# A change to a kernel

A Trainium2 kernel in raw Bass. Each change is traced through the code before it is run; then its result is given, and at the end why.

## The inputs

The reference program's inputs, by name, type and shape:

~~~text
L0_attn_x: float32 [1, 1024, 256]
L0_attn_wq: float32 [256, 256]
L0_attn_wk: float32 [256, 256]
L0_attn_wv: float32 [256, 256]
L0_attn_wo: float32 [256, 256]
L0_ffn_gate_weight: float32 [64, 256]
L0_ffn_w_gate: float32 [64, 256, 96]
L0_ffn_w_up: float32 [64, 256, 96]
L0_ffn_w_down: float32 [64, 96, 256]
~~~

## The kernel

This version passes the check below. Parts that the changes do not touch are left out, as marked.

~~~python
from contextlib import ExitStack
import concourse.bass as bass
from concourse import mybir
F32 = mybir.dt.float32
F32R = mybir.dt.float32r
BF16 = mybir.dt.bfloat16
I32 = mybir.dt.int32
U32 = mybir.dt.uint32
ALU = mybir.AluOpType
ACT = mybir.ActivationFunctionType
AX = mybir.AxisListType
P = 128
N = 1024
D = 256
NT = N // P
DC = D // P
H = 16
DK = D // H
HG = 4
G = H // HG
VW = 32
VC = 20
E = 64
K = 8
I = 96
W_ROW = DC * 2 * I
# ... lines 27 to 29 left out
EG = 4
NG = E // EG
XR = 272
ID, SLOT_AT = D, D + K
XROWS = N * K + 2 * P
SPILL_UNITS = 2 * P
# ... lines 36 to 39 left out
GBUFS = 4
# ... lines 41 to 44 left out
BOUNDED = "the table is made of experts clamped to E - 1"
B_BANKS, PV_BANK, A_BANKS = (0, 1, 2), 3, (5, 6, 7)
RING, GU_BANKS, EXTRA_BANK = (0, 1, 2), (5, 3), 7
# ... lines 48 to 56 stand in the diff
def a_units(i):
    if i < CT:
        low, width = [], (i + 1) * P
    else:
# ... lines 61 to 106 stand in the diff
                    here += units
    return at
def ring_order():
# ... lines 110 to 115 left out
def build(nc, x, cos, sin, w_in, w_out, w_gu, w_down, out):
    ctx = ExitStack()
    with ctx:
        def sb(name, shape, dt=F32):
            return ctx.enter_context(nc.sbuf_tensor(name, shape, dt))
        def sem(name):
            return ctx.enter_context(nc.semaphore(name))
# ... lines 123 to 129 left out
        x_sb = sb("x_sb", [P, NT, D])
        rows_sb = sb("rows", [P, 2 * (EG + 1) * XR + EG * D])
        rows = rows_sb[:, 0:NT * XR].rearrange("p (t d) -> p t d", d=XR)
        w_out_sb = sb("w_out_sb", [P, DC, D])
        ident = sb("ident", [P, P])
        ones = sb("ones", [P, P])
        ident_b = sb("ident_b", [P, P], BF16)
        ones_b = sb("ones_b", [P, P], BF16)
        zero_b = sb("zero_b", [P, P], BF16)
        before_b = sb("before_b", [P, P], BF16)
        base_b = sb("base_b", [P, P], BF16)
        mask_kq = sb("mask_kq", [P, P], BF16)
        fill_b = sb("fill_b", [P, 512], BF16)
# ... lines 143 to 149 left out
        v_aug = sb("v_aug", [P, NT, H, VC])
# ... lines 151 to 154 left out
        att_raw = sb("att_raw", [P, N])
        rec = sb("rec", [P, 4, HG])
        att = sb("att", [P, NT, D])
# ... lines 158 to 166 left out
        w_rank = sb("w_rank", [P, NT, K])
# ... lines 168 to 180 left out
        dst = sb("dst", [P, 4, EG + 1], I32)
        n_i = sb("n_i", [P, 2, E], I32)
        n_e = sb("n_e", [P, E])
        vectors = sb("vectors", [P, 4, E])
        columns = sb("columns", [P, 4])
        unit_at = sb("unit_at", [P, SPILL_UNITS])
# ... lines 187 to 197 stand in the diff
        attT = rows_sb[:, N:2 * N]
        front = ExitStack()
        def front_sb(name, shape, dt=F32):
            return front.enter_context(nc.sbuf_tensor(name, shape, dt))
        cos_sb = front_sb("cos_sb", [P, NT, DK])
        sin_sb = front_sb("sin_sb", [P, NT, DK])
        w_in_sb = front_sb("w_in_sb", [P, DC, WIN])
        xnT = front_sb("xnT", [P, DC, N])
        rope_c = front_sb("rope_c", [P, 2, 2 * D])
# ... lines 207 to 218 stand in the diff
        slot1 = [second.enter_context(nc.sbuf_tensor(name, [P, 2, HG, HALF], F32R)) for name in ("qz1", "kz1")]
        second.close()
        work = sb("work", [P, 2 * 2 * HG * HALF])
# ... lines 222 to 234 left out
        gathered = [work[:, b * K * D:(b + 1) * K * D].rearrange("p (k d) -> p k d", d=D) for b in range(GBUFS)]
# ... lines 236 to 240 left out
        qz = [slot0[0], slot1[0], slot2[0]]
        kz = [slot0[1], slot1[1], slot2[1]]
        ps = ctx.enter_context(nc.psum_tensor("ps", [P, 8, 512], F32))
# ... lines 244 to 252 left out
        s_clear = [sem(f"spare_rows_set{b}") for b in range(SLOTS)]
# ... lines 254 to 269 left out
        s_staged = [[sem(f"heads_staged{b}{c}") for c in range(2)] for b in range(SLOTS)]
        s_ap = sem("a_unit_made")
        s_ad = sem("a_unit_used")
        s_mx = sem("maxima_ready")
        s_neg = sem("negmax_ready")
        s_negd = [[sem(f"negmax_placed{b}{c}") for c in range(2)] for b in range(SLOTS)]
        s_bp = sem("scores_made")
        s_be = sem("probs_ready")
        s_pv = sem("pv_done")
        s_acc = sem("att_out")
        s_att = sem("att_normalised")
        s_aT = sem("att_transposed")
        s_aTe = sem("attT_ready")
        s_op = sem("out_projected")
        s_res = sem("residual_ready")
# ... lines 285 to 302 left out
        s_table = sem("spill_table")
# ... lines 304 to 329 left out
        s_ssc = sem("spill_results_scattered")
        s_sbeg = sem("spill_scatter_begun")
        s_srank = sem("spill_ranks")
# ... lines 333 to 338 stand in the diff
        SPILL_LOADS = 16 * 3 * EG
        CLEARS = (4, 4, 2)
        a_at = attention_order()
        a_order = [unit for units in a_at.values() for unit in units]
        a_no = {unit: n for n, unit in enumerate(a_order)}
        a_before = sum(len(units) for (g, _, _), units in a_at.items() if g < BEFORE_EXPERTS)
        neg_order = [unit[1:] for unit in a_order if unit[0] == "neg"]
        negs_before = sum(unit[0] == "neg" for unit in a_order[:a_before])
        assert len(neg_order) <= negs_before + 2
        ring = ring_order()
# ... lines 349 to 359 stand in the diff
        def ring_bank(kind, n, p):
            return ps[:, RING[ring_no[(kind, n, p)] % len(RING)], :]
        def wait_ring(eng, kind, n, p):
            turn = ring_no[(kind, n, p)] - len(RING)
            if turn >= 0:
                was, m, q = ring[turn]
# ... lines 366 to 379 left out
        def _(sp):
            xv = x.rearrange("(t p) d -> t p d", p=P)
            w_in_rows = w_in.rearrange("(c p) n -> p c n", p=P)
            for t in range(NT):
                sp.dma_start(x_sb[:, t, :], xv[t]).then_inc(s_x[t], 16)
# ... lines 385 to 387 left out
            sp.dma_start(w_out_sb[:, :, :], w_out.rearrange("(c p) n -> p c n", p=P)).then_inc(s_wload, 16)
# ... lines 389 to 393 left out
            def stage(g, c):
                n = slice(c * HALF, (c + 1) * HALF)
                f = D + g * HG * DK
                sp.wait_ge(s_clear[g % SLOTS], CLEARS[g % SLOTS])
                parts = qk_parts[f:f + HG * DK, :, n]
                for r, step, src in ((0, 1, parts), (32, 2, parts[:, 1:2]), (33, 2, parts[:, 0:1])):
                    sp.dma_start(kz[g % SLOTS][r:r // 32 * 32 + 32:step, c, :, :].bitcast(F32),
                                 src.rearrange("(j f) w n -> (f w) j n", j=HG)).then_inc(s_staged[g % SLOTS][c], 16)
                f = g * HG * DK
                for r in (0, 32):
                    sp.dma_start(qz[g % SLOTS][r:r + 2 * DK, c, :, :].bitcast(F32),
                                 qk_parts[f:f + HG * DK, :, n].rearrange("(j f) w n -> (f w) j n", j=HG),
                                 ).then_inc(s_staged[g % SLOTS][c], 16)
            def place_negmax(g, c):
                sp.wait_ge(s_neg, neg_order.index((g, c)) + 1)
                for r, src in ((96, neg_hi), (97, neg_lo)):
                    sp.dma_start(qz[g % SLOTS][r:r + 1, c, :, :].bitcast(F32).rearrange("o h (i q) -> o (h i) q", q=P),
                                 src[:, g % 2, c, :].bitcast(F32)).then_inc(s_negd[g % SLOTS][c], 16)
            for m in range(NT // 2):
                store_parts(m)
                if m == 1:
                    for b in range(2):
                        sp.wait_ge(s_parts[b], 32)
                    stage(0, 0)
# ... lines 418 to 425 stand in the diff
                sp.dma_start(wdn[n % 2][0:I, :], w_down[n].rearrange("i e d -> i (e d)")).then_inc(s_wd[n % 2], 16)
            def registers(table, top):
                _, v = nc.values_load_multi_w_load_instructions(
# ... lines 429 to 431 left out
            def load_rows(n):
                b = n % 2
                at = registers(first_i[0:1, n * EG:(n + 1) * EG], N * K)
                for e in range(EG):
                    sp.dma_start(xe[b][:, e, :], xd[bass.ds(at[e], P), :]).then_inc(s_xm[b], 16)
                for e in range(EG):
                    sp.dma_start(xe[b][e * EXTRA:(e + 1) * EXTRA, EG, :],
# ... lines 439 to 466 stand in the diff
                    n, i = (nc.s_assert_within(v[3 * e + a], 0, top, skip_runtime_bounds_check_because=BOUNDED)
                            for a, top in ((0, NG - 1), (1, EG - 1)))
                    sp.dma_start(wgu[0][:, e * W_ROW:(e + 1) * W_ROW],
                                 w_gu[bass.ds(n, 1), :, bass.ds(i, 1), :].rearrange("a p b w -> (a p) (b w)"),
                                 ).then_inc(s_spill, 16)
                    sp.dma_start(wdn[0][0:I, e * D:(e + 1) * D],
# ... lines 473 to 476 left out
            for n in range(NG):
# ... lines 478 to 495 left out
                if n == NG - 2:
                    sp.wait_ge(s_table, 2)
# ... lines 498 to 507 left out
            for t in range(NT):
                if t >= GBUFS:
                    if t % 2 == 0 and negs_before + t // 2 - 2 < len(neg_order):
                        place_negmax(*neg_order[negs_before + t // 2 - 2])
                    sp.wait_ge(s_sum, t - GBUFS + 1)
                sp.dma_start(gathered[t % GBUFS],
# ... lines 514 to 521 stand in the diff
        def _(pool):
            chained = [0]
            def link(ins):
                chained[0] += 1
                ins.then_inc(s_pchain, 1)
                pool.wait_ge(s_pchain, chained[0])
# ... lines 528 to 532 left out
            def spare_keys(b, w):
                pool.memset(token_half(kz[b], w, 0).bitcast(F32), 1.0).then_inc(s_clear[b], 1)
            spare_keys(0, 0)
            for n, (lo, hi) in enumerate(zip(LN_BATCHES, LN_BATCHES[1:])):
                pool.wait_ge(s_var, hi)
                pool.tensor_tensor(rstd[:, lo:hi], var_eps[:, lo:hi], minus_half[:, lo:hi], ALU.pow).then_inc(s_rstd, 1)
# ... lines 539 to 541 left out
            def constants(n):
                if n == 0:
# ... lines 544 to 547 left out
                    pool.memset(zero_b[:, :], 0.0).then_inc(s_const, 1)
# ... lines 549 to 561 left out
                if n == 3:
                    pool.memset(fill_b[:, :], 0.0).then_inc(s_const, 1)
# ... lines 564 to 575 left out
                if n == 5:
                    pool.memset(v_aug[:, :, :, DK:DK + 1], 1.0).then_inc(s_const, 1)
            def add_choices(t):
                pool.wait_ge(s_chosen, t)
                pool.wait_ge(s_before, t)
                pool.tensor_tensor(chosen_before[:, t, :], chosen_before[:, t - 1, :], chosen[:, t - 1, :],
                                   ALU.add).then_inc(s_before, 1)
# ... lines 583 to 614 left out
            def spill_group(s):
                pool.wait_ge(s_sye, s + 1)
                pool.sem_inc(s_sbeg, 1)
                scatter(yx_sb[0], dst[:, 0, EG:EG + 1], s_ssc)
            spill_group(0)
            pool.wait_ge(s_table, 2)
# ... lines 621 to 623 left out
        def _(act):
# ... lines 625 to 631 left out
            def spare_queries(b, w):
                act.activation(token_half(qz[b], w).rearrange("p (a n) -> p a n", n=512), zeros(64, P, HG),
                               ACT.Copy).then_inc(s_clear[b], 1)
            spare_queries(0, 0)
            spare_queries(0, 1)
            def xT_out(t):
                act.wait_ge(s_xT, t + 1)
                act.activation(xnT[:, :, t * P:(t + 1) * P],
                               ps[:, t % 2, 0:DC * P].rearrange("p (c n) -> p c n", n=P), ACT.Copy).then_inc(s_xTe, 1)
            def v_out(t):
# ... lines 642 to 644 left out
                act.activation(v_aug[:, t, :, 0:DK], bank[:, 0:D].rearrange("p (h c) -> p h c", c=DK),
                               ACT.Copy).then_inc(s_vlog, 1)
            def hi_out(t):
# ... lines 648 to 651 left out
                act.activation(part_hi[:, m % 2, :, t % 2 * P:(t % 2 + 1) * P],
                               ps[:, 6 + t % 2, :].rearrange("p (b n) -> p b n", n=P), ACT.Copy).then_inc(s_hi, 1)
# ... lines 654 to 664 left out
                act.wait_ge(s_parts[b], 64)
            for w in range(2):
                act.activation(token_half(qz[2], w).rearrange("p (a n) -> p a n", n=512), zeros(64, P, HG), ACT.Copy)
# ... lines 668 to 688 stand in the diff
                               scale=0.5).then_inc(s_th, 1)
            def xT_pair(n):
# ... lines 691 to 693 left out
                act.activation(xT[n % 2][:, 0:2, :, 0:P],
                               ring_bank("x", n, 0).rearrange("p (e c n) -> p e c n", e=2, c=DC),
                               ACT.Copy).then_inc(s_Xe[0], 1)
# ... lines 697 to 706 left out
            def spare_result(n):
                act.wait_ge(s_dnx, n + 1)
                act.activation(yx_sb[n % 2], ps[:, EXTRA_BANK, D:2 * D], ACT.Copy).then_inc(s_yxe, 1)
            def spill_group(s):
                act.wait_ge(s_sgu, s + 1)
                act.activation(spill_th, ps[0:I, GU_BANKS[0], 0:2 * EG * EXTRA].rearrange("p (e w n) -> p e w n", e=EG, w=2)
                               [:, :, 0, :], ACT.Tanh, scale=0.5).then_inc(s_sth, 1)
# ... lines 714 to 719 left out
                act.activation(yx_sb[0], ps[:, EXTRA_BANK, D:2 * D], ACT.Copy).then_inc(s_sye, 1)
            def experts():
                xT_pair(0)
                for n in range(NG):
                    if n == 1:
                        act.wait_ge(s_d, 1)
                        act.activation(logits[:, :, :], logits[:, :, :], ACT.Exp).then_inc(s_e, 1)
# ... lines 727 to 734 left out
                act.wait_ge(s_table, 2)
                more = load_more(act)
# ... lines 737 to 753 stand in the diff
                pe.wait_ge(s_xn, t + 1)
                if t >= 2:
                    pe.wait_ge(s_xTe, t - 1)
                for c in range(DC):
                    last = pe.transpose(ps[:, t % 2, c * P:(c + 1) * P], rows[:, t, c * P:(c + 1) * P], ident[:, :])
# ... lines 759 to 808 left out
            def a_free(unit):
                n = a_no[unit]
                if n >= len(A_BANKS):
                    pe.wait_ge(s_ad, n - len(A_BANKS) + 1)
                return a_bank(unit)
# ... lines 814 to 820 stand in the diff
                for n, j in enumerate(heads):
                    last = pe.matmul(bank[:, n * width:(n + 1) * width], head_rows(qz, g, j, i, 96),
                                     kz[g % SLOTS][0:96, lo // HALF, j, 0:width], start=True, stop=True,
                                     skip_group_check=True)
                    if diagonal:
                        last = pe.matmul(bank[:, (n + 1) * width - P:(n + 1) * width], mask_kq[:, :], ident_b[:, :],
                                         start=False, stop=True, skip_group_check=True)
                last.then_inc(s_ap, 1)
            def neg_transpose(g, c):
                bank = a_free(("neg", g, c))
                if c == 1:
                    pe.wait_ge(s_mx, g + 1)
                else:
# ... lines 834 to 874 stand in the diff
                last.then_inc(s_ap, 1)
            def spread_columns(q):
                bank = a_free(("table", q))
                pe.wait_ge(s_ones, 1)
# ... lines 879 to 892 stand in the diff
                    pe.wait_ge(s_xm[n % 2], 16 * EG * (n // 2 + 1))
                wait_ring(pe, "x", n, p)
# ... lines 895 to 938 left out
            def spill_group(s):
# ... lines 940 to 950 left out
                for e in range(EG):
                    for w in range(2):
                        at_bank = (2 * e + w) * EXTRA
                        for c in range(DC):
                            at = e * W_ROW + (2 * c + w) * I
                            last = pe.matmul(ps[0:I, GU_BANKS[0], at_bank:at_bank + EXTRA], wgu[0][:, at:at + I],
                                             xT[0][:, e, c, P:CAP], start=(c == 0), stop=(c == DC - 1),
                                             skip_group_check=True)
                last.then_inc(s_sgu, 1)
                pe.wait_ge(s_sh, s + 1)
                for e in range(EG):
                    last = pe.matmul(ps[EXTRA * e:EXTRA * (e + 1), EXTRA_BANK, D:2 * D], spill_h[:, e, :],
                                     wdn[0][0:I, e * D:(e + 1) * D], start=True, stop=True, skip_group_check=True)
                last.then_inc(s_sdn, 1)
            def experts():
                pe.wait_ge(s_ad, a_before)
# ... lines 967 to 973 stand in the diff
                    if n + 1 < NG:
                        transpose_pair(n + 1, 0)
# ... lines 976 to 983 left out
                pe.wait_ge(s_table, 2)
                more = load_more(pe)
                loop_groups(pe, more, spill_group)
# ... lines 987 to 1024 stand in the diff
        def _(dve):
            chained = [0]
            def link(ins):
                chained[0] += 1
                ins.then_inc(s_vchain, 1)
                dve.wait_ge(s_vchain, chained[0])
            def measure(t):
# ... lines 1032 to 1034 left out
                dve.tensor_scalar(var_eps[:, t:t + 1], moments[:, t, 1:2], EPS, None, ALU.add).then_inc(s_var, 1)
            def normalise(t):
                dve.wait_ge(s_rstd, sum(t >= border for border in LN_BATCHES))
                dve.tensor_scalar(rows[:, t, 0:D], x_sb[:, t, :], moments[:, t, 0:1], rstd[:, t:t + 1],
                                  ALU.subtract, ALU.mult).then_inc(s_xn, 1)
            def rotate(t):
# ... lines 1041 to 1047 left out
                dve.tensor_tensor(rope_c[:, t % 2, :].rearrange("p (h c) -> p h c", c=DK), qk, table(cos_sb),
                                  ALU.mult).then_inc(s_rope, 1)
                for odd in range(2):
                    dve.tensor_tensor(rope_s[:, t % 2, :].rearrange("p (h c) -> p h c", c=DK)[:, :, odd::2],
                                      qk[:, :, 1 - odd::2], table(sin_sb)[:, :, odd::2], ALU.mult).then_inc(s_rope, 1)
            def lo_out(t):
# ... lines 1054 to 1057 left out
                here = slice(t % 2 * P, (t % 2 + 1) * P)
                dve.tensor_tensor(part_lo[:, m % 2, :, here], ps[:, 6 + t % 2, :].rearrange("p (b n) -> p b n", n=P),
                                  part_hi[:, m % 2, :, here].bitcast(F32), ALU.subtract).then_inc(s_lo, 1)
# ... lines 1061 to 1126 left out
            def drops():
# ... lines 1128 to 1143 left out
            def spill_counts():
# ... lines 1145 to 1159 left out
            def spill_units():
# ... lines 1161 to 1168 left out
            def tables(q):
                dve.wait_ge(s_ap, a_no[("table", q)] + 1)
                bank = a_bank(("table", q))
                n = SPILL_UNITS
                if q == 0:
# ... lines 1174 to 1181 left out
                    dve.tensor_tensor(table_gi[0:1, :, 2], bank[0:1, n:2 * n], unit_at[0:1, :], ALU.add).then_inc(s_table, 1)
                else:
# ... lines 1184 to 1188 left out
                    dve.sem_inc(s_table, 1)
                dve.wait_ge(s_table, q + 1)
                dve.sem_inc(s_ad, 1)
            def use_max(g, i, u):
                unit = ("max", g, i, u)
                heads, _, width, diagonal = a_units(i)[u]
                bank = a_bank(unit)[:, 0:len(heads) * width].rearrange("p (h n) -> p h n", n=width)
                here = slice(heads[0], heads[-1] + 1)
                dve.wait_ge(s_ap, a_no[unit] + 1)
                best = mx[:, g % 2, i // CT, here, i % CT] if diagonal else mx_low[:, g % 2, here, i % CT]
                dve.tensor_reduce(best, bank, AX.X, ALU.max).then_inc(s_ad, 1)
                if i == CT and u == len(a_units(i)) - 1:
                    dve.wait_ge(s_ad, a_no[unit] + 1)
                    dve.tensor_tensor(mx[:, g % 2, 1, :, :], mx[:, g % 2, 1, :, :], mx_low[:, g % 2, :, :],
                                      ALU.max).then_inc(s_mx, 1)
            def use_neg(g, c):
                unit = ("neg", g, c)
                dve.wait_ge(s_ap, a_no[unit] + 1)
                if g >= 2:
                    dve.wait_ge(s_negd[g - 2][c], 32)
                bank = a_bank(unit)[0:HG * CT, 0:P]
                link(dve.tensor_scalar(neg_hi[:, g % 2, c, :], bank, -1.0, None, ALU.mult))
                dve.scalar_tensor_tensor(neg_lo[:, g % 2, c, :], bank, -1.0, neg_hi[:, g % 2, c, :].bitcast(F32),
                                         ALU.mult, ALU.subtract).then_inc(s_neg, 1)
                dve.wait_ge(s_neg, neg_order.index((g, c)) + 1)
                dve.sem_inc(s_ad, 1)
            def use_post(g, q):
                unit = ("post", g, q)
                dve.wait_ge(s_ap, a_no[unit] + 1)
                bank = a_bank(unit).rearrange("p (t h c) -> p t h c", h=HG, c=VW)
                link(dve.reciprocal(rec[:, :, :].rearrange("p t (h a) -> p t h a", a=1), bank[:, :, :, DK:DK + 1]))
                dve.tensor_tensor(
                    att[:, 4 * q:4 * q + 4, g * HG * DK:(g + 1) * HG * DK].rearrange("p t (h c) -> p t h c", c=DK),
                    bank[:, :, :, 0:DK],
                    rec[:, :, :].rearrange("p t (h a) -> p t h a", a=1).to_broadcast([P, 4, HG, DK]),
# ... lines 1224 to 1238 stand in the diff
                if n >= 1:
                    dve.wait_ge(s_dn, 2 * n + p - 1)
                    dve.wait_ge(s_dnx, n)
                bank = gate_up_banks(p)
                dve.scalar_tensor_tensor(sg[p][:, :, :], th[p][:, :, :], 1.0, bank[:, :, 0:CAP],
                                         ALU.add, ALU.mult).then_inc(s_sg, 1)
                dve.wait_ge(s_sg, n * 2 + p + 1)
                dve.tensor_tensor(hh[p][:, :, :], sg[p][:, :, :], bank[:, :, CAP:2 * CAP], ALU.mult).then_inc(s_h, 1)
# ... lines 1247 to 1258 left out
            def address(n):
# ... lines 1260 to 1269 left out
                dve.tensor_tensor(dst[:, n % 4, :], rank[:, :], drop[:, n, :], ALU.add).then_inc(s_dst, 1)
            def spill_group(s):
# ... lines 1272 to 1283 left out
                dve.tensor_reduce(rank[:, EG:EG + 1], later[:, EG, :], AX.X, ALU.add).then_inc(s_srank, 1)
                dve.wait_ge(s_srank, s * 3 + 2)
                dve.tensor_tensor(rank[:, EG:EG + 1], rank[:, EG:EG + 1], xe[0][:, EG, ID:ID + 1],
                                  ALU.add).then_inc(s_srank, 1)
                dve.wait_ge(s_srank, s * 3 + 3)
                dve.tensor_tensor(dst[:, 0, EG:EG + 1], rank[:, EG:EG + 1], drop_now[:, 0:1], ALU.add).then_inc(s_sdst, 1)
# ... lines 1290 to 1293 left out
                dve.scalar_tensor_tensor(spill_sg, spill_th, 1.0, bank[:, :, 0, :], ALU.add, ALU.mult).then_inc(s_ssg, 1)
                dve.wait_ge(s_ssg, s + 1)
                dve.tensor_tensor(spill_h, spill_sg, bank[:, :, 1, :], ALU.mult).then_inc(s_sh, 1)
            def experts():
# ... lines 1298 to 1300 left out
                for n in range(NG):
# ... lines 1302 to 1311 left out
                    if 3 <= n < 3 + K:
                        weights_of_rank(n - 3, 0)
                        weights_of_rank(n - 3, 1)
                spill_group(0)
# ... lines 1316 to 1351 stand in the diff
    from concourse.bass_utils import run_bass_kernel_spmd
    f32 = np.float32
    inv = (f32(10000.0) ** (-(np.arange(0, DK, 2, dtype=f32) / f32(DK)))).astype(f32)
    ang = (np.arange(N, dtype=f32)[:, None] * inv).astype(f32)
    cos = np.repeat(np.cos(ang), 2, axis=1).astype(f32)
    sin = np.repeat(np.sin(ang), 2, axis=1).astype(f32) * np.tile(np.array([-1, 1], f32), DK // 2)
# ... lines 1358 to 1375 left out
~~~

## The check

Each version is built for the chip and then run in the instruction-level simulator with its race detector on. The run must end, and the outputs must be finite and agree with the reference within bounds. A version can fail by a data race, a semaphore race, a deadlock, NaN or inf, wrong values, a read of memory that it has not written, or a refusal by the build. The simulator fills memory that was never written with NaN and refuses most reads of bytes that still belong to an earlier tile. The race detector takes semaphore waits and drains, with what follows from them, as order. Queue order serves between TensorE's matmuls and transposes, except in the row-tile case below; on another engine it does not order a compute instruction's write after an earlier compute instruction's read, whatever the distance. It also counts as data races, when nothing orders them, two engines on one PSUM bank and 32-partition quadrant, reads included; two matmuls from different row tiles of one tiling mode into one bank and quadrant; and two Pool instructions in which different Q7 cores both read or both write the same 16 partitions, the cores being counted from each operand's start partition. A wait on an engine's compute instruction covers its earlier compute instructions. Most reads of SBUF or PSUM bytes last written under another tensor's name are refused, padding included.

## Change 1, to the kernel above

~~~diff
--- before.py
+++ after.py
@@ -48,9 +48,11 @@
 HALF = N // 2
 CT = NT // 2
 SLOTS = 3
-AHEAD = HG * 12
-FIRST_STEPS = 6
-OUT_START = 12
+STEPS = [(0, kt) for kt in reversed(range(CT))] + [(1, kt) for kt in reversed(range(NT))]
+NS = len(STEPS)
+MAXIMA_AT = ((-1, NS, 68), (0, CT, 176), (0, NS, 296), (1, NS, 464), (2, NS, 576))
+SUMS_FROM = 16
+OUT_START, LAST_OUT = 14, 36
 NEG_LAG = 2
 STAGE_DMAS = 5
 BEFORE_EXPERTS = 2
@@ -61,46 +63,51 @@
         low, width = [((j,), 0, HALF, False) for j in range(HG)], (i + 1 - CT) * P
     heads = min(HG, HALF // width)
     return low + [(tuple(range(j, j + heads)), HALF if i >= CT else 0, width, True) for j in range(0, HG, heads)]
-def halves(kt):
-    return [(max(kt * P, lo), lo + HALF) for lo in (0, HALF) if kt * P < lo + HALF]
+def queries(step):
+    half, kt = STEPS[step]
+    return max(kt * P, half * HALF), (half + 1) * HALF
 def attention_order():
     stream = []
     for g in range(G):
-        tiles = list(reversed(range(NT)))
-        if g == 0:
-            tiles = tiles[CT:] + tiles[:CT]
+        tiles = list(reversed(range(CT))) + list(reversed(range(CT, NT)))
         for n, i in enumerate(tiles):
             units = a_units(i)
             for u, (heads, _, width, _) in enumerate(units):
                 stream.append((len(heads) * width // P, [("max", g, i, u)]))
                 if u == min(NEG_LAG, len(units) - 1) and n == CT:
-                    stream.append((0, [("neg", g, tiles[0] // CT)]))
-                if u == NEG_LAG and n == 0 and g > 1:
-                    stream.append((0, [("neg", g - 1, 0)]))
-        if g in (0, G - 1):
-            stream.append((0, [("neg", g, tiles[-1] // CT)]))
-    group_work = HG * NT * (NT + 1) // 2
+                    stream.append((0, [("neg", g, 0)]))
+                if u == min(NEG_LAG, len(units) - 1) and n == 0 and g > 0:
+                    stream.append((0, [("neg", g - 1, 1)]))
+        if g == G - 1:
+            stream.append((0, [("neg", g, 1)]))
+    weight = [(queries(step)[1] - queries(step)[0] + queries(step - 1)[1] - queries(step - 1)[0]) // P
+              for step in range(NS)]
     at, taken = {}, 0
     for g in range(-1, G + 1):
-        weight = [step + 1 + (step or (NT if g > 0 else 0)) for step in range(NT)]
-        for step in range(NT):
+        for step in range(NS):
             for j in range(HG):
                 here = at[(g, step, j)] = []
-                if step == 1 and j == HG - 1 and g >= 1:
-                    here += [("post", g - 1, q) for q in range(2)]
-                if (g, step, j) == (0, 7, 3):
+                if (step, j) == (7, HG - 1) and 0 <= g < G:
+                    here += [("post", g, 0)]
+                if (step, j) == (3, HG - 1) and g >= 1:
+                    here += [("post", g - 1, 1)]
+                if (g, step, j) == (1, 5, 3):
                     here += [("table", q) for q in range(2)]
-                if g == G - 1 and step * HG + j >= OUT_START:
-                    n = step * HG + j - OUT_START
-                    here += [("att", n)] if n < NT else []
-                    here += [("out", n - 1)] if 1 <= n <= NT else []
-                if g < 0:
-                    first = HG * CT * (CT + 1) // 2
-                    share = first * (j + 1) // HG if step == 0 else \
-                        first + (group_work + AHEAD - first) * min(step, FIRST_STEPS) // FIRST_STEPS
-                else:
-                    share = group_work * (g + 1) + AHEAD + group_work * (
-                        sum(weight[:step]) * HG + weight[step] * (j + 1)) // (sum(weight) * HG)
+                if g == G - 1:
+                    for c, start, count in ((0, OUT_START, NT), (1, LAST_OUT, CT)):
+                        n = step * HG + j - start
+                        here += [("att", c, n)] if 0 <= n < count else []
+                        here += [("out", c, n - 1)] if 1 <= n <= count else []
+                marks = [((m, e), units) for m, e, units in MAXIMA_AT]
+                now = (g, step + 1)
+                share = MAXIMA_AT[-1][2]
+                for (at_0, units_0), (at_1, units_1) in zip([((-1, 0), 0)] + marks, marks):
+                    if at_0 < now <= at_1 or (at_0[1] == NS and (at_0[0] + 1, 0) < now <= at_1):
+                        first = at_0[1] if at_0[0] == at_1[0] else 0
+                        span = sum(weight[first:at_1[1]]) * HG
+                        done = sum(weight[first:step]) * HG + weight[step] * (j + 1)
+                        share = units_0 + (units_1 - units_0) * done // span
+                        break
                 while stream and (taken < share or stream[0][0] == 0):
                     work, units = stream.pop(0)
                     taken += work
@@ -187,11 +194,6 @@
         steps_f = sb("steps_f", [P, SPILL_TURNS])
         steps_i = sb("steps_i", [P, 1], I32)
         att_flat = att[:, :, :].rearrange("p t d -> p (t d)")
-        spread = att_flat[:, 0:3 * SPILL_UNITS]
-        inside = att_flat[:, 3 * SPILL_UNITS:4 * SPILL_UNITS]
-        rest = att_flat[:, 4 * SPILL_UNITS:5 * SPILL_UNITS]
-        picked = att_flat[:, 5 * SPILL_UNITS:6 * SPILL_UNITS].rearrange("p (v e) -> p v e", e=E)
-        table_e = att_flat[0:1, 6 * SPILL_UNITS:7 * SPILL_UNITS].bitcast(I32)
         table_gi = sb("table_gi", [1, SPILL_UNITS, 3], I32)
         chosen_before = att_flat[:, 0:NT * E // 2].bitcast(BF16).rearrange("p (t e) -> p t e", e=E)
         attT_first = rows_sb[:, 0:N]
@@ -207,12 +209,18 @@
         rope_s = front_sb("rope_s", [P, 2, 2 * D])
         qk_rot = front_sb("qk_rot", [P, 2, 2 * D])
         front.close()
-        probs = sb("probs", [P, 2, HG, N])
-        probs_flat = probs[:, :, :, :].rearrange("p b h n -> p (b h n)")
+        probs = sb("probs", [P, 2, HG, HALF])
+        g_second = sb("gate_up_second", [P, EG * W_ROW])
+        d_second = sb("down_second", [P, EG * D])
+        spread = g_second[:, 0:3 * SPILL_UNITS]
+        inside = g_second[:, 3 * SPILL_UNITS:4 * SPILL_UNITS]
+        rest = g_second[:, 4 * SPILL_UNITS:5 * SPILL_UNITS]
+        picked = g_second[:, 5 * SPILL_UNITS:6 * SPILL_UNITS].rearrange("p (v e) -> p v e", e=E)
+        table_e = d_second[0:1, 0:SPILL_UNITS].bitcast(I32)
         g_first = sb("gate_up_first", [P, EG * W_ROW])
         xe_size = (EG + 1) * XR
-        wgu = [g_first[:, :], probs_flat[:, 0:EG * W_ROW]]
-        wdn = [rows_sb[:, 2 * xe_size:2 * xe_size + EG * D], probs_flat[:, EG * W_ROW:EG * W_ROW + EG * D]]
+        wgu = [g_first[:, :], g_second[:, :]]
+        wdn = [rows_sb[:, 2 * xe_size:2 * xe_size + EG * D], d_second[:, :]]
         xe = [rows_sb[:, b * xe_size:(b + 1) * xe_size].rearrange("p (e d) -> p e d", d=XR) for b in range(2)]
         slot0 = [sb("qz0", [P, 2, HG, HALF], F32R), sb("kz0", [P, 2, HG, HALF], F32R)]
         second = ExitStack()
@@ -333,6 +341,7 @@
         s_sdst = sem("spill_addressed")
         s_g = [sem(f"results_gathered{b}") for b in range(GBUFS)]
         s_sum = sem("ranks_summed")
+        s_rsum = sem("rank_added")
         s_comb = sem("token_tile_combined")
         s_out = sem("stored")
         CONSTS = 11
@@ -349,11 +358,8 @@
         ring_no = {turn: n for n, turn in enumerate(ring)}
         def a_bank(unit):
             return ps[:, A_BANKS[a_no[unit] % len(A_BANKS)], :]
-        b_order = [(g, kt, j, lo) for g in range(G) for kt in reversed(range(NT)) for j in range(HG)
-                   for lo, _ in halves(kt)]
-        b_numbers = {unit: n for n, unit in enumerate(b_order)}
-        def b_no(g, kt, j, lo=None):
-            return b_numbers[(g, kt, j, halves(kt)[-1][0] if lo is None else lo)]
+        def b_no(g, step, j):
+            return (g * NS + step) * HG + j
         def head_rows(tile, g, j, tile_no, rows_):
             c, t = divmod(tile_no, CT)
             return tile[g % SLOTS][0:rows_, c, j, t * P:(t + 1) * P]
@@ -418,8 +424,8 @@
             for b in range(2):
                 sp.wait_ge(s_parts[b], 64)
             stage(0, 1)
+            stage(1, 0)
             stage(1, 1)
-            stage(1, 0)
             def load_gate_up(n):
                 sp.dma_start(wgu[n % 2], w_gu[n].rearrange("p e w -> p (e w)")).then_inc(s_wg[n % 2], 16)
             def load_down(n):
@@ -439,28 +445,24 @@
                                  xd[bass.ds(at[e] + P, EXTRA), :]).then_inc(s_xx[b], 16)
             place_negmax(*neg_order[0])
             load_gate_up(0)
+            stage(2, 0)
             stage(2, 1)
-            stage(2, 0)
-            def stage_last():
-                sp.wait_ge(s_bp, b_no(0, 0, HG - 1) + 1)
-                stage(3, 1)
-                stage(3, 0)
-            place_negmax(*neg_order[1])
-            for g, c in neg_order[2:negs_before]:
-                if (g, c) == (2, 1):
-                    stage_last()
+            for g, c in neg_order[1:4]:
                 place_negmax(g, c)
-            if (2, 1) not in neg_order[2:negs_before]:
-                stage_last()
+            sp.wait_ge(s_bp, b_no(0, NS - 1, HG - 1) + 1)
+            stage(SLOTS, 0)
+            stage(SLOTS, 1)
             sp.wait_ge(s_scat, 16 * NT * K)
             sp.wait_ge(s_first, 1)
             sp.wait_ge(s_filled, 16)
             load_rows(0)
             load_down(0)
             load_rows(1)
-            sp.wait_ge(s_pv, BEFORE_EXPERTS * NT)
+            sp.wait_ge(s_table, 2)
             load_gate_up(1)
             load_down(1)
+            for g, c in neg_order[4:negs_before]:
+                place_negmax(g, c)
             def load_spill(s):
                 v = registers(table_gi[0:1, bass.ds(s * EG, EG), :], N * K)
                 for e in range(EG):
@@ -514,8 +516,11 @@
                              yd[t * P * K:(t + 1) * P * K, :].rearrange("(p k) d -> p k d", k=K),
                              ).then_inc(s_g[t % GBUFS], 16)
             for t in range(NT):
-                sp.wait_ge(s_res, t // 2 + 1)
                 sp.wait_ge(s_comb, t + 1)
+                if t < CT:
+                    sp.wait_ge(s_ad, a_no[("out", 1, t)] + 1)
+                else:
+                    sp.wait_ge(s_res, (t - CT) // 2 + 1)
                 sp.dma_start(out.rearrange("(t p) d -> t p d", p=P)[t], x_sb[:, t, :]).then_inc(s_out, 16)
             sp.wait_ge(s_out, 16 * NT)
         @block.gpsimd
@@ -668,21 +673,19 @@
                 act.activation(token_half(kz[2], w).rearrange("p (a n) -> p a n", n=512), zeros(64, P, HG),
                                ACT.Copy, bias=1.0).then_inc(s_clear[2], 1)
             def exps(g, step, j):
-                kt = NT - 1 - step
-                if step >= 2 or g > 0:
-                    act.wait_ge(s_pv, g * NT + step - 1)
-                for lo, hi in halves(kt):
-                    n = b_no(g, kt, j, lo)
-                    act.wait_ge(s_bp, n + 1)
-                    act.activation(probs[:, step % 2, j, lo:hi],
-                                   ps[:, B_BANKS[n % len(B_BANKS)], lo % HALF:(hi - 1) % HALF + 1],
-                                   ACT.Exp, scale=DK ** -0.5).then_inc(s_be, 1)
-            def att_out(g):
-                act.wait_ge(s_pv, (g + 1) * NT)
+                if (g, step) > (0, 1):
+                    act.wait_ge(s_pv, g * NS + step - 1)
+                lo, hi = queries(step)
+                n = b_no(g, step, j)
+                act.wait_ge(s_bp, n + 1)
+                act.activation(probs[:, step % 2, j, lo % HALF:HALF],
+                               ps[:, B_BANKS[n % len(B_BANKS)], lo % HALF:HALF],
+                               ACT.Exp, scale=DK ** -0.5).then_inc(s_be, 1)
+            def att_out(g, q):
+                act.wait_ge(s_pv, g * NS + (CT, NS)[q])
                 if g >= 1:
-                    act.wait_ge(s_ap, a_no[("post", g - 1, 1)] + 1)
-                act.activation(att_raw[:, :], ps[:, PV_BANK:PV_BANK + 2, :].rearrange("p a b -> p (a b)"),
-                               ACT.Copy).then_inc(s_acc, 1)
+                    act.wait_ge(s_ap, a_no[("post", g - 1, q)] + 1)
+                act.activation(att_raw[:, q * HALF:(q + 1) * HALF], ps[:, PV_BANK + q, :], ACT.Copy).then_inc(s_acc, 1)
             def tanh(n, p, width):
                 act.wait_ge(s_gu, n * 2 + p + 1)
                 act.activation(th[p][:, :, 0:width], gate_up_banks(p)[:, :, 0:width], ACT.Tanh,
@@ -737,17 +740,18 @@
                 loop_groups(act, more, spill_group)
             for g in range(G):
                 if g == BEFORE_EXPERTS:
-                    att_out(g - 1)
+                    att_out(g - 1, 1)
                     experts()
-                for step in range(NT):
+                for step in range(NS):
                     for j in range(HG):
                         exps(g, step, j)
-                    if g > 0 and step == 0 and g != BEFORE_EXPERTS:
-                        att_out(g - 1)
-            att_out(G - 1)
-            for q in range(2):
-                act.wait_ge(s_aT, q + 1)
-                act.activation(attT[:, q * HALF:(q + 1) * HALF], ps[:, q, :], ACT.Copy).then_inc(s_aTe, 1)
+                    if step == 1 and g > 0 and g != BEFORE_EXPERTS:
+                        att_out(g - 1, 1)
+                    if step == CT + 1:
+                        att_out(g, 0)
+            att_out(G - 1, 1)
+            act.wait_ge(s_aT, 1)
+            act.activation(attT[:, HALF:N], ps[:, 0, :], ACT.Copy).then_inc(s_aTe, 1)
         @block.tensor
         def _(pe):
             def x_transpose(t):
@@ -814,7 +818,7 @@
             def max_scores(g, i, u):
                 heads, lo, width, diagonal = a_units(i)[u]
                 if u == 0:
-                    for c in range(1 if g == 0 and i < CT else 2):
+                    for c in range(1 if i < CT else 2):
                         pe.wait_ge(s_staged[g % SLOTS][c], 16 * STAGE_DMAS * (g // SLOTS + 1))
                     pe.wait_ge(s_clear[g % SLOTS], CLEARS[g % SLOTS])
                 bank = a_free(("max", g, i, u))
@@ -834,41 +838,36 @@
                     pe.wait_ge(s_ad, a_no[("max", g, 0, 0)] + 1)
                 pe.transpose(bank[0:HG * CT, 0:P], mx[:, g % 2, c, :, :].rearrange("p h i -> p (h i)"),
                              ident[:, :]).then_inc(s_ap, 1)
-            def scores(g, kt, j):
-                for lo, hi in halves(kt):
-                    n = b_no(g, kt, j, lo)
-                    if n >= len(B_BANKS):
-                        pe.wait_ge(s_be, n - len(B_BANKS) + 1)
-                    a, b = lo % HALF, (hi - 1) % HALF + 1
-                    bank = ps[:, B_BANKS[n % len(B_BANKS)], :]
-                    last = pe.matmul(bank[:, a:b], head_rows(kz, g, j, kt, P), qz[g % SLOTS][:, lo // HALF, j, a:b],
-                                     start=True, stop=True, skip_group_check=True)
-                    if lo == kt * P:
-                        last = pe.matmul(bank[:, a:a + P], ident_b[:, :], mask_kq[:, :], start=False, stop=True,
-                                         skip_group_check=True)
-                    last.then_inc(s_bp, 1)
-            def pv(g, step, half):
-                kt = NT - 1 - step
-                if half == 0:
-                    pe.wait_ge(s_be, b_no(g, kt, HG - 1) + 1)
-                    if step == 0:
-                        if g >= 1:
-                            pe.wait_ge(s_acc, g)
-                        for b in range(2):
-                            pe.matmul(ps[:, PV_BANK + b, :], zero_b[:, :], fill_b[:, :], start=True, stop=True)
-                ranges = halves(kt)
-                last = None
-                if half == 0 or len(ranges) == 2:
-                    lo, hi = ranges[-1 - half]
-                    for j in range(HG):
-                        last = pe.matmul(ps[VW * j:VW * j + VC, PV_BANK + lo // HALF, lo % HALF:(hi - 1) % HALF + 1],
-                                         v_aug[:, kt, g * HG + j, :], probs[:, step % 2, j, lo:hi],
-                                         start=False, stop=True, skip_group_check=True)
-                if half == len(ranges) - 1:
-                    last.then_inc(s_pv, 1)
+            def scores(g, step, j):
+                half, kt = STEPS[step]
+                lo, hi = queries(step)
+                n = b_no(g, step, j)
+                if n >= len(B_BANKS):
+                    pe.wait_ge(s_be, n - len(B_BANKS) + 1)
+                a = lo % HALF
+                bank = ps[:, B_BANKS[n % len(B_BANKS)], :]
+                last = pe.matmul(bank[:, a:HALF], head_rows(kz, g, j, kt, P), qz[g % SLOTS][:, half, j, a:HALF],
+                                 start=True, stop=True, skip_group_check=True)
+                if lo == kt * P:
+                    last = pe.matmul(bank[:, a:a + P], ident_b[:, :], mask_kq[:, :], start=False, stop=True,
+                                     skip_group_check=True)
+                last.then_inc(s_bp, 1)
+            def pv(g, step):
+                half, kt = STEPS[step]
+                lo, hi = queries(step)
+                pe.wait_ge(s_be, b_no(g, step, HG - 1) + 1)
+                if step in (0, CT):
+                    if g >= 1:
+                        pe.wait_ge(s_acc, 2 * (g - 1) + half + 1)
+                    pe.matmul(ps[:, PV_BANK + half, :], zero_b[:, :], fill_b[:, :], start=True, stop=True)
+                for j in range(HG):
+                    last = pe.matmul(ps[VW * j:VW * j + VC, PV_BANK + half, lo % HALF:HALF],
+                                     v_aug[:, kt, g * HG + j, :], probs[:, step % 2, j, lo % HALF:HALF],
+                                     start=False, stop=True, skip_group_check=True)
+                last.then_inc(s_pv, 1)
             def post(g, q):
                 bank = a_free(("post", g, q))
-                pe.wait_ge(s_acc, g + 1)
+                pe.wait_ge(s_acc, 2 * g + q + 1)
                 for t in range(4):
                     last = pe.transpose(bank[:, t * P:(t + 1) * P], att_raw[:, (4 * q + t) * P:(4 * q + t + 1) * P],
                                         ident[:, :])
@@ -879,14 +878,14 @@
                 pe.wait_ge(s_spread, 1)
                 lo, hi = ((0, 2 * SPILL_UNITS), (2 * SPILL_UNITS, 3 * SPILL_UNITS))[q]
                 pe.matmul(bank[:, 0:hi - lo], ones[:, :], spread[:, lo:hi], start=True, stop=True).then_inc(s_ap, 1)
-            def att_transpose(t):
-                bank = a_free(("att", t))
-                pe.wait_ge(s_att, 4)
-                pe.transpose(bank[:, 0:P], att[:, t, 0:P], ident[:, :]).then_inc(s_ap, 1)
-            def out_first(t):
-                bank = a_free(("out", t))
-                pe.wait_ge(s_ad, a_no[("att", t)] + 1)
-                pe.matmul(bank[:, 0:D], attT_first[:, t * P:(t + 1) * P], w_out_sb[:, 0, :],
+            def att_transpose(c, t):
+                bank = a_free(("att", c, t))
+                pe.wait_ge(s_att, (4, 2 * G - 1)[c])
+                pe.transpose(bank[:, 0:P], att[:, t, c * P:(c + 1) * P], ident[:, :]).then_inc(s_ap, 1)
+            def out_part(c, t):
+                bank = a_free(("out", c, t))
+                pe.wait_ge(s_ad, a_no[("att", c, t)] + 1)
+                pe.matmul(bank[:, 0:D], (attT_first, attT)[c][:, t * P:(t + 1) * P], w_out_sb[:, c, :],
                           start=True, stop=True).then_inc(s_ap, 1)
             def transpose_pair(n, p):
                 if p == 0:
@@ -967,7 +966,7 @@
                 transpose_pair(0, 0)
                 transpose_pair(0, 1)
                 transpose_spare(0)
-                pe.wait_ge(s_acc, BEFORE_EXPERTS)
+                pe.wait_ge(s_acc, 2 * BEFORE_EXPERTS)
                 for n in range(NG):
                     gate_up(n, 0)
                     gate_up(n, 1)
@@ -987,38 +986,34 @@
                 pe.wait_ge(s_ye, 2 * NG)
                 pe.wait_ge(s_sye, more * TURN + 1)
             make = {"max": max_scores, "neg": neg_transpose, "post": post, "table": spread_columns,
-                    "att": att_transpose, "out": out_first}
+                    "att": att_transpose, "out": out_part}
             for g in range(-1, G + 1):
                 if g == BEFORE_EXPERTS:
-                    for half in range(2):
-                        pv(g - 1, NT - 1, half)
+                    pv(g - 1, NS - 1)
                     experts()
-                for step in range(NT):
-                    kt = NT - 1 - step
-                    if step == 0 and 0 <= g < G:
-                        pe.wait_ge(s_negd[g % SLOTS][1], 32 * (g // SLOTS + 1))
-                    if kt == CT - 1 and 0 <= g < G:
-                        pe.wait_ge(s_negd[g % SLOTS][0], 32 * (g // SLOTS + 1))
+                for step in range(NS):
+                    half, kt = STEPS[step]
+                    if step in (0, CT) and 0 <= g < G:
+                        pe.wait_ge(s_negd[g % SLOTS][half], 32 * (g // SLOTS + 1))
                     if step == 0 and g == 0:
                         pe.wait_ge(s_smap, 1)
                     for j in range(HG):
                         if 0 <= g < G:
-                            scores(g, kt, j)
+                            scores(g, step, j)
                         for kind, *what in a_at[(g, step, j)]:
                             make[kind](*what)
-                        if j % 2 == 1 and 0 <= g < G and step >= 1:
-                            pv(g, step - 1, j // 2)
-                        if j % 2 == 1 and g >= 1 and g != BEFORE_EXPERTS and step == 0:
-                            pv(g - 1, NT - 1, j // 2)
-            for q in range(2):
-                pe.wait_ge(s_att, 2 * (G - 1) + q + 1)
-                for t in range(CT):
-                    last = pe.transpose(ps[:, q, t * P:(t + 1) * P], att[:, q * CT + t, P:2 * P], ident[:, :])
-                last.then_inc(s_aT, 1)
-            for m in range(NT // 2):
-                pe.wait_ge(s_aTe, m // 2 + 1)
+                        if j == 1 and 0 <= g < G and step >= 1:
+                            pv(g, step - 1)
+                        if j == 1 and g >= 1 and g != BEFORE_EXPERTS and step == 0:
+                            pv(g - 1, NS - 1)
+            pe.wait_ge(s_att, 2 * G)
+            for t in range(CT):
+                last = pe.transpose(ps[:, 0, t * P:(t + 1) * P], att[:, CT + t, P:2 * P], ident[:, :])
+            last.then_inc(s_aT, 1)
+            pe.wait_ge(s_aTe, 1)
+            for m in range(CT // 2):
                 for t in (2 * m, 2 * m + 1):
-                    last = pe.matmul(ps[:, 2 + m, t % 2 * D:(t % 2 + 1) * D], attT[:, t * P:(t + 1) * P],
+                    last = pe.matmul(ps[:, 1 + m, t % 2 * D:(t % 2 + 1) * D], attT[:, (CT + t) * P:(CT + t + 1) * P],
                                      w_out_sb[:, 1, :], start=True, stop=True)
                 last.then_inc(s_op, 1)
         @block.vector
@@ -1224,15 +1219,19 @@
                     ALU.mult).then_inc(s_att, 1)
                 dve.wait_ge(s_att, 2 * g + q + 1)
                 dve.sem_inc(s_ad, 1)
-            def use_att(t):
-                unit = ("att", t)
-                if t == 0:
+            summed, projected = [0], {}
+            def use_att(c, t):
+                unit = ("att", c, t)
+                if (c, t) == (0, 0):
                     dve.wait_ge(s_scat, 16 * NT * K)
                 dve.wait_ge(s_ap, a_no[unit] + 1)
-                dve.tensor_copy(attT_first[:, t * P:(t + 1) * P], a_bank(unit)[:, 0:P]).then_inc(s_ad, 1)
-            def use_out(t):
-                unit = ("out", t)
+                dve.tensor_copy((attT_first, attT)[c][:, t * P:(t + 1) * P], a_bank(unit)[:, 0:P]).then_inc(s_ad, 1)
+            def use_out(c, t):
+                unit = ("out", c, t)
                 dve.wait_ge(s_ap, a_no[unit] + 1)
+                if summed[0]:
+                    dve.wait_ge(s_rsum, summed[0])
+                projected[t] = a_no[unit] + 1
                 dve.tensor_tensor(x_sb[:, t, :], a_bank(unit)[:, 0:D], x_sb[:, t, :], ALU.add).then_inc(s_ad, 1)
             def hidden(n, p):
                 dve.wait_ge(s_th, n * 2 + p + 1)
@@ -1316,36 +1315,40 @@
                 dve.wait_ge(s_table, 2)
                 more = load_more(dve)
                 loop_groups(dve, more, spill_group)
-            def combine(t):
-                dve.wait_ge(s_g[t % GBUFS], 16 * (t // GBUFS + 1))
-                for k in range(K):
-                    last = dve.scalar_tensor_tensor(x_sb[:, t, :], gathered[t % GBUFS][:, k, :], w_rank[:, t, k:k + 1],
-                                                    x_sb[:, t, :], ALU.mult, ALU.add)
-                    link(last)
-                dve.sem_inc(s_sum, 1)
-                dve.sem_inc(s_comb, 1)
-            prepare = {(0, 0): drops, (0, 3): spill_counts, (0, 4): spill_units}
-            combine_at = {(2 + (3 + t) // NT, (3 + t) % NT): t for t in range(NT)}
+            def sum_rank(t, k):
+                if k == 0:
+                    dve.wait_ge(s_g[t % GBUFS], 16 * (t // GBUFS + 1))
+                if summed[0]:
+                    dve.wait_ge(s_rsum, summed[0])
+                if t in projected:
+                    dve.wait_ge(s_ad, projected[t])
+                last = dve.scalar_tensor_tensor(x_sb[:, t, :], gathered[t % GBUFS][:, k, :], w_rank[:, t, k:k + 1],
+                                                x_sb[:, t, :], ALU.mult, ALU.add)
+                last.then_inc(s_rsum, 1)
+                summed[0] += 1
+                if k == K - 1:
+                    dve.wait_ge(s_rsum, summed[0])
+                    dve.sem_inc(s_sum, 1)
+                    dve.sem_inc(s_comb, 1)
+            prepare = {(0, 5): drops, (0, 9): spill_counts, (1, 2): spill_units}
             use = {"att": use_att, "out": use_out, "table": tables, "max": use_max, "neg": use_neg, "post": use_post}
             for g in range(-1, G + 1):
                 if g == BEFORE_EXPERTS:
                     experts()
-                for step in range(NT):
+                for step in range(NS):
                     for j in range(HG):
                         for kind, *what in a_at[(g, step, j)]:
                             use[kind](*what)
+                        turn = ((g - BEFORE_EXPERTS) * NS + step) * HG + j - SUMS_FROM
+                        if 0 <= turn < NT * K:
+                            sum_rank(turn // K, turn % K)
                     if (g, step) in prepare:
                         prepare[(g, step)]()
-                    if (g, step) in combine_at:
-                        combine(combine_at[(g, step)])
             dve.wait_ge(s_ad, len(a_order))
-            for m in range(NT // 2):
+            for m in range(CT // 2):
                 dve.wait_ge(s_op, m + 1)
-                two = x_sb[:, 2 * m:2 * m + 2, :].rearrange("p t d -> p (t d)")
-                dve.tensor_tensor(two, ps[:, 2 + m, :], two, ALU.add).then_inc(s_res, 1)
-            dve.wait_ge(s_res, NT // 2)
-            for t in range(len(combine_at), NT):
-                combine(t)
+                two = x_sb[:, CT + 2 * m:CT + 2 * m + 2, :].rearrange("p t d -> p (t d)")
+                dve.tensor_tensor(two, ps[:, 1 + m, :], two, ALU.add).then_inc(s_res, 1)
 def kernel(**inputs):
     import numpy as np
     import concourse.bacc as bacc
~~~

### Trace

1. Hunks in order.
- Constants: `STEPS` replaces the key-tile loop, with NS = 12; `MAXIMA_AT`, `SUMS_FROM`, `OUT_START`, `LAST_OUT`.
- `attention_order`: tile order, positions of neg, post, table, att and out units, hence A banks 5, 6, 7 and `s_ad`/`s_ap` numbers.
- Spill scratch moves from `att_flat` to `g_second`/`d_second`; `probs` halves; `wgu[1]`, `wdn[1]` move.
- `s_rsum` added; `b_no` becomes arithmetic.
- SP: order of stage, place_negmax and loads; `s_table` wait; store waits.
- Act: `exps`, `att_out` per half, last `attT` half.
- PE: `scores`, `pv`, `post`, `att`/`out` with a chunk index, tail in banks 0 to 2.
- DVE: `use_att`, `use_out`, `sum_rank`, `prepare` times, tail.

2. Unit stream. Group work: tiles 3, 2, 1, 0 give 16+12+8+4 = 40; tiles 7 to 4 give 16·4+40 = 104; 144 per group, 576 in all, which is the last mark. Weights are 5,3,5,7,5,3,5,7,8,8,8,8 = 72. At g = -1 the share ends at 68, i.e. 40 plus seven units of tile 7; neg(0,0) falls at 52. Does neg(0,1) come before scores (0, step 4)? It sits at 144+12 = 156, and the share at (0,3,3) is 176: yes. neg(1,0) at 196, before g = 1. neg(1,1) at 300, at (1,0,1), before (1,4). neg(2,0) at 340 and neg(2,1) at 444 are under 464, so `negs_before` = 6. neg(3,0) at 484; neg(3,1) after 576 is popped as zero work at (2,11,3). The assertion 8 <= 6+2 holds.

3. Maxima operands. For i < CT only chunk 0 of staging is awaited; `lo` = 0 and `head_rows` picks c = 0, so only chunk 0 is read. `mx` half 1 is finished by `i == CT`, now the last tile; neg(g,1) follows in the next group behind `pe.wait_ge(s_mx, g + 1)`. Group g+2 rewrites `mx` after DVE's `s_ap` wait in `use_neg(g, c)`, so the transpose has read it.

4. SP deadlock question. place(1,1) precedes `s_bp` >= 48, stage(3), and `s_scat`. neg(1,1) needs PE and DVE at (1,0), with groups 1 and 2 staged. stage(3) is needed by unit 432, late in g = 1; nothing SP waits for before it is that late. Then `s_table` >= 2 comes at (1,5,3), after spill_units at (1,2). place(2,0) and (2,1) are needed first at g = 2. No cycle. Slot 0 is overwritten only after all 48 score units of g = 0, and max units of g = 0 ended earlier on PE's queue.

5. neg(3,*) in the gather loop: t = 4 gives index 6, t = 6 gives index 7. Before t = 6 SP needs `s_sum` >= 2, whose last turn is (2,7,3). Gather 6 is used at (3,4,0); place(3,1) waits on DVE's (2,11,3). Closes.

6. Probs and PV. `exps` uses buffer step % 2 and waits `s_pv` >= g·12+step-1, the count of pv(step-2); NS is even, so group edges match: (1,0) waits 11, which is pv(0,10). pv(g, step-1) is issued at j = 1 of the next step and pv(g-1,11) at step 0, j = 1, before any score that would need blocked exps. At g = 2 pv(1,11) is issued before experts. Each probs range written, `lo % HALF:HALF`, is the one read. Masks: kt = 4 gives lo = 512 = kt·P, masked; kt = 3 in half 1 gives lo = 512, unmasked, as causality wants.

7. `s_acc` runs (0,0)=1, (0,1)=2, (1,0)=3, (1,1)=4. pv(1,0) waits 1, pv(1,4) waits 2, post(0,0) waits 1, post(0,1) waits 2, experts wait 4. Could a PV bank be read by Act while PE writes it? Halves use banks 3 and 4, and the zeroing matmul waits for Act's read of that bank. The Trainium skill's PSUM page guards by bank and quadrant; these waits do that. The zeroing matmul writes all 128 partitions, so the later copy reads no unwritten bytes. The `start=True` clears only its own bank; the four pv matmuls use distinct 32-partition column strips.
`att_raw` halves: att_out(g,0) at step 5 waits for post(g-1,0), issued at (g-1,7); att_out(g,1) waits for post(g-1,1) at (g,3) while running in g+1. Both earlier on PE.

8. SBUF overlays. Old probs was 32768 bytes. New: probs 16384, g_second 6144, d_second 4096, then g_first 26624 to 32768. Front without `w_in_sb`: 512+512+8192+3·4096 = 21504 bytes; w_in_sb is 8·WIN, and the line for WIN is left out. With q, k, v and 64 router columns (832) front ends at 28160, so g_first now overlaps the end of `qk_rot`. Is `load_gate_up(0)` early enough to race? It follows `place_negmax(*neg_order[0])`, which waits on neg(0,0); that needs tile-7 maxima, which need stage(0,1), after `s_parts` >= 64, after the transposes of every qk_rot tile. Ordered. qz0, cleared early by Act, starts at 32768, past 28160.

9. Scratch moved. spread 768 + inside 256 + rest 256 + picked 256 = 1536 = EG·W_ROW exactly. DVE writes it from (1,2) on. `load_gate_up(1)` overwrites it after `s_table` 2, which follows the tables; the lines inside `tables(1)` are left out, but the same count already releases `table_gi` to the register loads. All of wgu[1] and the 96 rows of wdn[1] come from the DMAs under the same names.
`chosen_before` stays in att columns 0:256 of tile 0, and post(0,0) now writes tile 0, columns 0:64, at (0,7), before spill_counts at (0,9). Does spill_counts read it? Its body is left out; before the change, `spread` in the spill code covered those very columns. No printed line shows a later read.

10. Sums. Turns 0 to 63 run from (2,4,0) to (3,7,3), covering all 64. Read-after-write on x_sb: `dve.wait_ge(s_rsum, summed[0])` before each rank and each `use_out`; `projected[t]` makes a rank wait for out(0,t). out(0,t) falls at turns 15 to 22 of g = 3; for t = 7 at (3,5,2), its ranks from (3,6,0). out(1,t) follows at (3,9,1) to (3,10,0). Its order behind out(0,t) comes through PE's `s_ad` wait, then DVE's `s_ap` wait. Gather reuse waits on `s_sum`, raised after the last rank's wait.

11. Output projection. att(0) waits `s_att` 4, post(1,1), at (2,3). att(1,t), t = 0 to 3, waits 7, post(3,0) at (3,7,3), before (3,9,0). attT columns 1024 to 1536 overlie xe, idle after experts; DVE's `s_ap` wait orders PE's reads. Tail: `s_att` 8 implies att_out(3,1), after all exps, so banks 0 to 2 are free. Act fills attT HALF:N, the columns read by PE for tiles 4 to 7. DVE adds banks 1 and 2 to tiles 4-5 and 6-7. Stores wait `s_ad` of out(1,t) for t < 4, and `s_res` 1,1,2,2 for the rest.

12. Forecast. No fault follows from the printed lines. The riskiest new access is the gate-and-up load into g_first over qk_rot, closed by `sp.wait_ge(s_neg, neg_order.index((g, c)) + 1)`. The remaining doubt is the unseen spill_counts body against att's earlier write. A pass is expected.

Verdict before the run: it passes the check (chance of passing: 77 in 100).

### Result

The version passed the check. It also gave the right result on a Trainium2 chip.

## Why change 1 passed

A near version failed with a data race:

~~~text
RaceCondition: Single-core race (core 0)
READ(x_sb) without proper synchronization with prior op WRITE(x_sb) which is DVE instruction #618, but this READ is only synchronized with DVE instructions through #616.
[cut]
~~~

From that version to this one:

~~~diff
--- before.py
+++ after.py
@@ -1220,4 +1220,5 @@
                 dve.wait_ge(s_att, 2 * g + q + 1)
                 dve.sem_inc(s_ad, 1)
+            summed, projected = [0], {}
             def use_att(c, t):
                 unit = ("att", c, t)
@@ -1229,6 +1230,7 @@
                 unit = ("out", c, t)
                 dve.wait_ge(s_ap, a_no[unit] + 1)
-                if c == 1:
-                    dve.wait_ge(s_comb, t + 1)
+                if summed[0]:
+                    dve.wait_ge(s_rsum, summed[0])
+                projected[t] = a_no[unit] + 1
                 dve.tensor_tensor(x_sb[:, t, :], a_bank(unit)[:, 0:D], x_sb[:, t, :], ALU.add).then_inc(s_ad, 1)
             def hidden(n, p):
@@ -1317,11 +1319,14 @@
                 if k == 0:
                     dve.wait_ge(s_g[t % GBUFS], 16 * (t // GBUFS + 1))
-                if t or k:
-                    dve.wait_ge(s_rsum, t * K + k)
+                if summed[0]:
+                    dve.wait_ge(s_rsum, summed[0])
+                if t in projected:
+                    dve.wait_ge(s_ad, projected[t])
                 last = dve.scalar_tensor_tensor(x_sb[:, t, :], gathered[t % GBUFS][:, k, :], w_rank[:, t, k:k + 1],
                                                 x_sb[:, t, :], ALU.mult, ALU.add)
                 last.then_inc(s_rsum, 1)
+                summed[0] += 1
                 if k == K - 1:
-                    dve.wait_ge(s_rsum, t * K + K)
+                    dve.wait_ge(s_rsum, summed[0])
                     dve.sem_inc(s_sum, 1)
                     dve.sem_inc(s_comb, 1)
~~~

The change could most easily have broken in `x_sb`, where rank sums and the first output projection now interleave on DVE. With `SUMS_FROM = 16`, out(0,t) falls at sum turns 47 to 54. Six of the eight tiles are already fully summed when their projection comes, and tile 7 has not begun. Only tile 6 is in progress: turn 52 adds rank 4, turn 53 runs `use_out(0, 6)` and then rank 5.

The near version's `use_out` waited on sums only for `c == 1`, and `sum_rank` waited on `s_rsum` alone, never on the projection's `s_ad`. So out(0,6) read what rank 4 had written, and rank 5 read what out(0,6) had written, both unordered. The message names a read of `x_sb` after DVE #618, ordered only through #616. The pair is likely rank 4 then out(0,6); out(0,6) then rank 5 shows the same gap of two.

Here `dve.wait_ge(s_rsum, summed[0])` stands before every projection after the first sum, and `dve.wait_ge(s_ad, projected[t])` before every later rank of that tile. The deciding rule, from the message and the Trainium skill's VectorE page, is that DVE program order does not make a same-engine read after write safe. The near version on a chip: not run.

The trace in hindsight. The forecast was right. Step 10 decided it: it quotes `dve.wait_ge(s_rsum, summed[0])` and names `projected[t]`, the two waits the near version lacked. It worked through tile 7, though, and passed over tile 6, the one tile whose projection falls among its ranks; step 12 then ranked the `g_first` load as riskiest.

Step 2 is false in "neg(1,1) at 300, at (1,0,1)": `taken` is 296 and the share at (1,0,0) is 298, so the unit and neg(1,1) go at (1,0,0).

Step 8 guessed a width of 832 for `WIN`, and step 9 rested on the left-out `spill_counts` body. The clean run settles the doubt about `chosen_before` for this check.

To carry over. When two in-place accumulations into one buffer are interleaved on VectorE, find the tile where they alternate and check that each waits on the other's latest completion, in both directions.
